# A change to a kernel

A Trainium2 kernel in Tile. Each change is traced through the code before it is run; then its result is given, and at the end why.

## The inputs

From the reference program:

~~~python
kernel_name = 'mk_gps_d4_gnn_r8_0fbc34'
~~~

The reference program's inputs, by name, type and shape:

~~~text
x: float32 [1250, 512]
src: int32 [20000]
dst: int32 [20000]
L0_gnn_W: float32 [512, 512]
L0_gnn_b: float32 [512]
L0_mix_ln1_g: float32 [2, 512]
L0_mix_ln1_b: float32 [2, 512]
L0_mix_ln2_g: float32 [2, 512]
L0_mix_ln2_b: float32 [2, 512]
L0_mix_Wq: float32 [2, 512, 512]
L0_mix_bq: float32 [2, 512]
L0_mix_Wk: float32 [2, 512, 512]
L0_mix_bk: float32 [2, 512]
L0_mix_Wv: float32 [2, 512, 512]
L0_mix_bv: float32 [2, 512]
L0_mix_Wo: float32 [2, 512, 512]
L0_mix_bo: float32 [2, 512]
L0_mix_proj: float32 [2, 256, 64]
L0_mix_W1: float32 [2, 512, 2048]
L0_mix_b1: float32 [2, 2048]
L0_mix_W2: float32 [2, 2048, 512]
L0_mix_b2: float32 [2, 512]
L0_ffn_gate_w: float32 [8, 512]
L0_ffn_w1: float32 [8, 512, 128]
L0_ffn_b1: float32 [8, 128]
L0_ffn_w2: float32 [8, 128, 512]
L0_ffn_b2: float32 [8, 512]
L0_ffn_sw1: float32 [512, 512]
L0_ffn_sb1: float32 [512]
L0_ffn_sw2: float32 [512, 512]
L0_ffn_sb2: float32 [512]
L1_gnn_W_l: float32 [512, 512]
L1_gnn_b_l: float32 [512]
L1_gnn_W_r: float32 [512, 512]
L1_gnn_gamma: float32 [512]
L1_gnn_beta: float32 [512]
L1_mix_norm_w: float32 [1, 1, 512]
L1_mix_w_qkv: float32 [512, 1536]
L1_mix_mem_kv: float32 [2, 8, 64, 8]
L1_mix_w_out: float32 [512, 512]
L1_mix_b_out: float32 [512]
L1_mix_out_norm_w: float32 [1, 1, 512]
L1_ffn_gw1: float32 [512, 256]
L1_ffn_gb1: float32 [256]
L1_ffn_gw2: float32 [256, 8]
L1_ffn_gb2: float32 [8]
L1_ffn_we1: float32 [8, 512, 1024]
L1_ffn_be1: float32 [8, 1024]
L1_ffn_we2: float32 [8, 1024, 512]
L1_ffn_be2: float32 [8, 512]
L2_gnn_W1: float32 [512, 512]
L2_gnn_b1: float32 [512]
L2_gnn_W2: float32 [512, 512]
L2_gnn_b2: float32 [512]
L2_mix_Wqkv: float32 [1536, 512]
L2_mix_Wout: float32 [512, 512]
L2_mix_bout: float32 [512]
L2_ffn_gate_w: float32 [512, 8]
L2_ffn_w1: float32 [8, 512, 256]
L2_ffn_w2: float32 [8, 256, 256]
L2_ffn_w3: float32 [8, 256, 512]
L2_ffn_n1: float32 [8, 256]
L2_ffn_n2: float32 [8, 256]
L3_gnn_W: float32 [512, 512]
L3_gnn_b: float32 [512]
L3_mix_W_v: float32 [512, 512]
L3_mix_W_theta: float32 [512, 512]
L3_ffn_gate_w: float32 [8, 512]
L3_ffn_w1: float32 [8, 512, 256]
L3_ffn_b1: float32 [8, 256]
L3_ffn_w2: float32 [8, 256, 512]
L3_ffn_b2: float32 [8, 512]
~~~

## The kernel

This version passes the check below. Parts that the changes do not touch are left out, as marked.

~~~python
from contextlib import ExitStack
import concourse.bass as bass
import concourse.tile as tile
from concourse import mybir
from concourse._compat import with_exitstack
from concourse.masks import make_identity
F32 = mybir.dt.float32
F16 = mybir.dt.float16
BF16 = mybir.dt.bfloat16
I32 = mybir.dt.int32
AF = mybir.ActivationFunctionType
OP = mybir.AluOpType
AX = mybir.AxisListType
T = 1250
D = 512
P = 128
NT, TP = 10, 125
NC = D // P
CH = [(0, 500), (500, 500), (1000, 250)]
H, C = 8, 64
E = 8
NB = 256
NE = 20000
EC = NE // TP
NMEM = 8
SL = 128
# ... lines 27 to 32 stand in the diff
    ("L0_ffn_b1", 8), ("L0_ffn_sb1", 4),
    ("L1_gnn_b_l", 4), ("L1_gnn_gamma", 4), ("L1_gnn_beta", 4),
    ("L1_mix_norm_w", 4), ("L1_ffn_gb1", 2), ("L1_ffn_be1", 64),
    ("L2_gnn_b1", 4), ("L2_ffn_n1", 16), ("L2_ffn_n2", 16), ("L3_ffn_b1", 16),
# ... lines 37 to 43 left out
def gps_d4_kernel(ctx: ExitStack, tc: tile.TileContext, a: dict, out: bass.AP):
# ... lines 45 to 49 left out
    wpool = ctx.enter_context(tc.tile_pool(name="wpool", bufs=3))
    dram = ctx.enter_context(tc.tile_pool(name="dram", bufs=1, space=bass.MemoryType.DRAM))
# ... lines 52 to 75 left out
    nc.gpsimd.iota(rev, pattern=[[0, NT], [-1, E]], base=E, channel_multiplier=0,
# ... lines 77 to 80 left out
    nc.gpsimd.affine_select(tri, onesh, pattern=[[1, TP]], base=-1, channel_multiplier=-1,
                            compare_op=OP.is_ge, fill=0.0)
    upto = const.tile([TP, E, E], F32, name="upto")
    nc.gpsimd.affine_select(upto, ones[:TP, :E * E].rearrange("p (a b) -> p a b", b=E),
                            pattern=[[1, E], [-1, E]], base=0, channel_multiplier=0,
                            compare_op=OP.is_ge, fill=0.0)
    def whole(name, shape, dt, pattern, base=0, mult=0):
        t = const.tile(shape, dt, name=name)
        nc.gpsimd.iota(t, pattern=pattern, base=base, channel_multiplier=mult,
# ... lines 90 to 93 left out
    for k in range(2):
        nc.gpsimd.iota(tokid[:, 0, k, :], pattern=[[1, NT]], base=0, channel_multiplier=0,
                       allow_small_or_imprecise_dtypes=True)
        nc.gpsimd.iota(tokid[:, 1, k, :], pattern=[[0, NT]], base=0, channel_multiplier=1,
                       allow_small_or_imprecise_dtypes=True)
    ks = const.tile([TP, 15], F32, name="ks")
    loadi = const.tile([1, NLOAD], F32, name="loadi")
    for o, pattern, base in ((ks[:, 0:10], [[SL, 10]], 0), (ks[:, 10:15], [[2 * SL, 5]], SL),
                             (loadi[:, :NPAIR], [[2, NPAIR]], 0),
                             (loadi[:, NPAIR:], [[1, NLOAD - NPAIR]], 2 * NPAIR)):
        nc.gpsimd.iota(o, pattern=pattern, base=base, channel_multiplier=0,
# ... lines 105 to 115 left out
    def bank():
        return psum.tile([P, 512], F32, tag="ps", name="ps")
# ... lines 118 to 132 left out
    def fea(c):
        return slice(c * P, (c + 1) * P)
    def mm(o, pairs):
        n = len(pairs)
        for i, (l, r) in enumerate(pairs):
            nc.tensor.matmul(o, l, r, start=(i == 0), stop=(i == n - 1))
    def transposed(src):
        ps = bank()
        for c in range(NC):
            nc.tensor.transpose(ps[:, tok(c)], src[:, fea(c)], ident[:TP, :TP])
        return ps[:, :NC * TP].rearrange("p (c t) -> p c t", t=TP)
    def ln_stats(src):
# ... lines 145 to 150 left out
        nc.scalar.activation(rstd, mv[:, :, 1], AF.Sqrt, bias=eps5[:TP])
# ... lines 152 to 156 left out
    def ln_one(o, src, t):
# ... lines 158 to 161 left out
        nc.scalar.activation(mv[:, 2:3], mv[:, 1:2], AF.Sqrt, bias=eps5[:TP])
# ... lines 163 to 186 left out
    def ln_rows(pool, rows, then):
        xT = trn(pool, "xnT")
        for t in range(NT):
# ... lines 190 to 193 left out
            nc.scalar.activation(mv[:, 2:3], mv[:, 1:2], AF.Sqrt, bias=eps5[:TP])
# ... lines 195 to 205 left out
        nc.vector.tensor_tensor(dst, ps, dst, op=OP.add)
# ... lines 207 to 210 left out
    def top2(sc):
        r = []
        for i in range(2):
# ... lines 214 to 218 left out
            first = S.small.tile([TP, NT], F32, tag="first", name="first")
            nc.vector.tensor_reduce(first, eq, AX.X, OP.max)
            oh = S.small.tile([TP, NT, E], F32, tag=f"oh{i}", name=f"oh{i}")
            nc.vector.tensor_tensor(oh, rev, bc(first, E), op=OP.is_equal)
# ... lines 223 to 228 left out
    def softmax8(lg):
        m = S.small.tile([TP, NT], F32, tag="sm", name="sm")
        nc.vector.tensor_reduce(m, lg, AX.X, OP.max)
        s = S.small.tile([TP, NT, E], F32, tag="sc", name="sc")
        nc.vector.tensor_tensor(s, lg, bc(m, E), op=OP.subtract)
# ... lines 234 to 236 left out
        nc.vector.tensor_tensor(s, s, bc(m, E), op=OP.mult)
        return s
    def combine(m1, oh1, m2, oh2, soft):
        w1 = S.small.tile([TP, NT], F32, tag="w1", name="w1")
        w2 = S.small.tile([TP, NT], F32, tag="w2", name="w2")
        if soft:
            nc.vector.tensor_tensor(w2, m2, m1, op=OP.subtract)
            nc.scalar.activation(w2, w2, AF.Exp)
            nc.vector.tensor_scalar(w1, w2, 1.0, None, op0=OP.add)
            nc.vector.reciprocal(w1, w1)
            nc.vector.tensor_tensor(w2, w2, w1, op=OP.mult)
        else:
# ... lines 249 to 252 left out
            nc.vector.tensor_tensor(w1, m1, s, op=OP.mult)
            nc.vector.tensor_tensor(w2, m2, s, op=OP.mult)
        comb = S.small.tile([TP, NT, E], F32, tag="comb", name="comb")
        nc.vector.tensor_tensor(comb, oh1, bc(w1, E), op=OP.mult)
        c2 = S.small.tile([TP, NT, E], F32, tag="c2", name="c2")
        nc.vector.tensor_tensor(c2, oh2, bc(w2, E), op=OP.mult)
        nc.vector.tensor_tensor(comb, comb, c2, op=OP.add)
        return comb, w1, w2
    def place(tmp, n_, oh1, oh2, w1, w2):
        def sm(name, shape, dt=F32):
            return (S.small if name in ("r_idx", "r_w", "r_exi") else tmp).tile(shape, dt, tag=name, name=name, bufs=1)
        v = nc.vector
        m = sm("r_m", [TP, NT + 1, E], BF16)
        v.tensor_tensor(m[:, :NT, :], oh1, oh2, op=OP.add)
        v.memset(m[:, NT, :], 0.0)
        ps = bank()
# ... lines 269 to 273 left out
        rank = sm("r_rank", [TP, NT + 1, E])
        v.tensor_copy(rank, ps[:TP, :w].rearrange("p (t e) -> p t e", e=E))
        le = sm("r_le", [TP, E, 15])
        v.tensor_tensor(le, ks[:, None, :].to_broadcast([TP, E, 15]), bc(rank[:, NT, :], 15), op=OP.is_lt)
        n = sm("r_n", [TP, 2, E])
# ... lines 279 to 281 left out
        pm = sm("r_pm", [TP, 2, E, E])
        for k in range(2):
            v.tensor_tensor(pm[:, k, :, :], upto, n[:, k:k + 1, :].to_broadcast([TP, E, E]), op=OP.mult)
        end = sm("r_end", [TP, 2, E])
        v.tensor_reduce(end, pm, AX.X, OP.add)
        base = sm("r_base", [TP, 1])
        v.tensor_scalar(base, end[:, 1, E - 1:E], 2.0, 2.0 * NPAIR, op0=OP.mult, op1=OP.max)
        th = sm("r_th", [1, 2, E])
        v.tensor_scalar(th[:, 0, :], end[:1, 0, :], base[:1, :], None, op0=OP.add)
        v.tensor_scalar(th[:, 1, :], end[:1, 1, :], 2.0, None, op0=OP.mult)
        le2 = sm("r_le2", [1, NLOAD, 2 * E])
        v.tensor_tensor(le2, bc(loadi, 2 * E), th.rearrange("p k e -> p (k e)")[:, None, :]
                        .to_broadcast([1, NLOAD, 2 * E]), op=OP.is_ge)
        ex = sm("r_ex", [1, NLOAD])
        v.tensor_reduce(ex, le2, AX.X, OP.add)
# ... lines 297 to 304 stand in the diff
        v.tensor_scalar(q[:, 1, :], n[:, 1, :], 2.0 * SL, None, op0=OP.mult)
        v.tensor_tensor(q[:, 2, :], end[:, 0, :], n[:, 0, :], op=OP.subtract)
        v.scalar_tensor_tensor(q[:, 2, :], end[:, 1, :], -2.0, q[:, 2, :], op0=OP.mult, op1=OP.add)
        v.tensor_scalar(q[:, 2, :], q[:, 2, :], base, float(SL), op0=OP.add, op1=OP.mult)
        def q_(k):
            return q[:, k:k + 1, :].to_broadcast([TP, NT, E])
        single = sm("r_single", [TP, NT, E])
        v.tensor_tensor(single, rank[:, :NT, :], q_(1), op=OP.is_ge)
        v.tensor_tensor(single, single, q_(2), op=OP.mult)
        slot = sm("r_slot", [TP, NT, E])
        v.tensor_tensor(slot, rank[:, :NT, :], q_(0), op=OP.add)
        v.tensor_tensor(slot, slot, single, op=OP.add)
        own = sm("r_own", [TP, 2, NT, E])
        v.tensor_tensor(own[:, 0], oh1, slot, op=OP.mult)
        v.tensor_tensor(own[:, 1], oh2, slot, op=OP.mult)
        slf = sm("r_slf", [TP, 2, NT])
# ... lines 321 to 323 left out
        ln = sm("r_ln", [TP, 2 * NT], I32)
        v.tensor_scalar(ln, sl, SL - 1, None, op0=OP.bitwise_and)
        ti = sm("r_ti", [TP, 2 * NT], I32)
        v.tensor_scalar(ti, sl, 7, None, op0=OP.logical_shift_right)
        lnh = sm("r_lnh", [TP, 2, 2 * NT], BF16)
        v.tensor_copy(lnh[:, 0, :], ln)
        v.tensor_copy(lnh[:, 1, :], ti)
        ohl = sm("r_ohl", [TP, 2 * NT, SL], BF16)
        v.tensor_tensor(ohl, bc(lnh[:, 0, :], SL), lanes[:, None, :].to_broadcast([TP, 2 * NT, SL]), op=OP.is_equal)
        oht = sm("r_oht", [TP, 3, 2 * NT, NTI], BF16)
        v.tensor_tensor(oht[:, 0], bc(lnh[:, 1, :], NTI), lanes[:, None, :NTI].to_broadcast([TP, 2 * NT, NTI]),
                        op=OP.is_equal)
        for k in range(2):
            v.tensor_tensor(oht[:, 1 + k], oht[:, 0], bc(tokid[:, k].rearrange("p k t -> p (k t)"), NTI), op=OP.mult)
        ps = bank()
        mm(ps[:, :2 * NTI].rearrange("p (k i) -> p k i", k=2), [(ohl[:, j, :], oht[:, 1:, j, :]) for j in range(2 * NT)])
        got = sm("r_got", [SL, 2, NTI])
        v.tensor_copy(got, ps[:, :2 * NTI].rearrange("p (k i) -> p k i", k=2))
        idf = sm("r_idf", [SL, NTI])
        v.scalar_tensor_tensor(idf, got[:, 0, :], float(TP), got[:, 1, :], op0=OP.mult, op1=OP.add)
        idx = sm("r_idx", [SL, NTI], I32)
        v.tensor_copy(idx, idf)
        def weights():
            rest = sm("r_rest", [TP, 2, NT])
            v.tensor_copy(rest[:, 0, :], w1)
            v.tensor_copy(rest[:, 1, :], w2)
            piece = sm("r_piece", [TP, 3, 2, NT], BF16)
# ... lines 351 to 354 left out
            ohw = sm("r_ohw", [TP, 3, 2 * NT, NTI], BF16)
            for k in range(3):
                v.tensor_tensor(ohw[:, k], oht[:, 0], bc(piece[:, k].rearrange("p k t -> p (k t)"), NTI), op=OP.mult)
            ps = bank()
            mm(ps[:, :3 * NTI].rearrange("p (k i) -> p k i", k=3),
               [(ohl[:, j, :], ohw[:, :, j, :]) for j in range(2 * NT)])
            w = sm("r_w", [SL, NTI])
# ... lines 362 to 375 stand in the diff
            w = self.weights(e, len(self.got))
            xg = []
            for t in tiles:
                g = self.pool.tile([SL, D], F32, tag="xg", name="xg", bufs=self.bufs)
                nc.gpsimd.indirect_dma_start(g, None, self.rows,
                                             bass.IndirectOffsetOnAxis(ap=self.idx[:, t:t + 1], axis=0))
                xg.append(g)
            self.got.append((tiles, w, xg))
# ... lines 384 to 393 stand in the diff
            ps = bank()
            for c in range(NC):
                nc.tensor.transpose(ps[:, fea(c)], g[:, fea(c)], ident)
            nc.vector.tensor_copy(xgT[:, :, j * SL:(j + 1) * SL], ps.rearrange("p (c s) -> p c s", c=NC))
        return xgT
    def put(pool, ps, i, yd, scale):
        y = pool.tile([SL, D], F32, tag="y", name="y", bufs=3)
        nc.scalar.mul(y, ps, scale)
        nc.scalar.dma_start(yd[i * SL:(i + 1) * SL, :], y)
    yds = [dram.tile([NTI * SL, D], F32, name=f"yd{n}") for n in range(3)]
    slots = [const.tile([TP, 2 * NT], I32, name=f"slots{n}") for n in range(3)]
    def arrive(pool, n, yd, t):
        for k in range(2):
            y = pool.tile([TP, D], F32, tag=f"came{k}", name=f"came{k}", bufs=2)
            nc.gpsimd.indirect_dma_start(y, None, yd,
                                         bass.IndirectOffsetOnAxis(ap=slots[n][:, k * NT + t:k * NT + t + 1], axis=0))
            nc.vector.tensor_tensor(x[:, t, :], x[:, t, :], y, op=OP.add)
    def gate_logits(xT, gw, kc=NC):
        ps = bank()
# ... lines 413 to 420 left out
        def tile(self, xT, t):
            mm(self.ps[:TP, t * E:(t + 1) * E], [(xT[:, c, tok(t)], self.gw[:, c, :]) for c in range(self.kc)])
# ... lines 423 to 445 left out
    def ffn_unit(pool, xT, w1, w2, act, b1, finish):
        for c0, cn in CH:
            hT = pool.tile([P, NC, 500], F32, tag="hT", name="hT", bufs=2)
            for f in range(NC):
                ps = bank()
                mm(ps[:, :cn], [(w1[:, c, fea(f)], xT[:, c, c0:c0 + cn]) for c in range(NC)])
                nc.scalar.activation(hT[:, f, :cn], ps[:, :cn], act, bias=b1(f))
            for t, o in tiles_of(c0, cn):
                finish(t, hT, slice(o, o + TP), w2)
    def plain_finish(dst):
        def f(t, hT, at, w2):
            ps = bank()
            mm(ps[:TP, :], [(hT[:, k, at], w2[:, k, :]) for k in range(NC)])
# ... lines 459 to 468 left out
    adj = dram.tile([T * T + P, 1], F32, name="adj")
    class Graph:
        def __init__(self, pool, first, x):
            self.pool = pool
            self.next = 0
            nc.vector.tensor_scalar(first, x[:, 7:, :].rearrange("p t d -> p (t d)")[:, :T], 3e38, 0.0,
                                    op0=OP.is_gt, op1=OP.is_lt)
            for t in range(NT):
                move(nc.gpsimd, adj[t * TP * T:(t + 1) * TP * T, :].rearrange("(p d) o -> p (d o)", d=T), first)
            nc.gpsimd.dma_start(adj[T * T:T * T + TP, :], first[:, 0:1])
            self.count = pool.tile([TP, EC], F32, name="count")
            self.cell = pool.tile([TP, EC], I32, name="cell")
        def start(self, z):
            pool = self.pool
            with tc.tile_pool(name="edges", bufs=1) as ep:
                half = EC // 2
                ei = ep.tile([half, 2, 2, TP], I32, name="ei")
                for k, n in enumerate(("src", "dst")):
                    nc.sync.dma_start(ei[:, k, :, :], a[n].rearrange("(p c e) -> p c e", c=2, e=TP))
                kf = ep.tile([half, 2, TP], F32, name="kf")
                nc.vector.tensor_scalar(kf, ei[:, 0], float(T), None, op0=OP.mult)
                nc.vector.tensor_tensor(kf, kf, ei[:, 1], op=OP.add)
                self.keys = dram.tile([EC, TP], F32, name="keys")
                nc.sync.dma_start(self.keys.rearrange("(p c) e -> p (c e)", c=2), kf.rearrange("p c e -> p (c e)"))
                self.key = pool.tile([TP, EC], F32, name="key")
                ps = bank()
                for c in range(2):
                    nc.tensor.transpose(ps[:TP, c * half:(c + 1) * half], kf[:, c, :], ident[:half, :half])
                nc.vector.tensor_copy(self.key.rearrange("p (h c) -> p c h", c=2),
                                      ps[:TP, :EC].rearrange("p (c h) -> p c h", c=2))
            self.waste = pool.tile([TP, 1], F32, name="waste")
            nc.gpsimd.iota(self.waste, pattern=[[0, 1]], base=T * T, channel_multiplier=1,
                           allow_small_or_imprecise_dtypes=True)
            self.off = pool.tile([TP, EC], F32, name="off")
            nc.vector.tensor_scalar(self.off, self.key, self.waste, None, op0=OP.subtract)
            self.mask = pool.tile([TP, TP], F32, name="mask")
            nc.gpsimd.affine_select(self.mask, ones[:TP, :TP], pattern=[[1, TP]], base=0,
                                    channel_multiplier=-1, compare_op=OP.is_ge, fill=128.0)
            no = self.pool.tile([TP, TP], F32, name="no")
            nc.vector.tensor_scalar(no, z[:, :TP], 3e38, 0.0, op0=OP.is_gt, op1=OP.is_lt)
            nc.vector.tensor_tensor(self.mask, self.mask, no, op=OP.add)
        def add(self):
# ... lines 511 to 525 left out
            m = pool.tile([TP, EG], F32, tag="first", name="first", bufs=2)
# ... lines 527 to 555 left out
    def inv_sqrt_deg(deg):
        r = S.small.tile([TP, NT], F32, tag="dis", name="dis")
        nc.scalar.activation(r, deg, AF.Sqrt, bias=ones[:TP, 0:1])
# ... lines 559 to 561 left out
        ps = bank()
        mm(ps[:TP, :], [(AT[:, s, tok(d)], src[:, s, :]) for s in range(NT)])
        return ps[:TP, :]
    def gained(xT, t, ps, gb):
        g, b, k = gb
        for c in range(NC):
            if c % 2:
                nc.scalar.activation(xT[:, c, tok(t)], ps[:, c, :], AF.Identity, bias=col(b, k + c), scale=col(g, k + c))
# ... lines 570 to 572 left out
    def l0_front(pool, x0, xn, hs):
# ... lines 574 to 577 left out
        before = None
        for t in range(NT + 1):
            if t < NT:
                mv = ln_one(xn[:, t, :], x0, t)
                r = S.small.tile([TP, 2], F32, tag="r2", name="r2", bufs=4)
                nc.vector.tensor_tensor(r[:, 0:1], mv[:, 2:3], mv[:, 2:3], op=OP.mult)
                nc.scalar.activation(r[:, 1:2], mv[:, 1:2], AF.Sqrt, bias=eps5[:TP], scale=r[:, 0:1])
# ... lines 585 to 598 left out
    def l0_gnn(hs, xn):
# ... lines 600 to 602 left out
        for t in range(NT):
# ... lines 604 to 606 left out
            nc.scalar.activation(u, u, AF.Relu, scale=dis[:, t:t + 1])
# ... lines 608 to 611 left out
    def l0_attention(pool, i, xm, yT=None, aside=lambda: None):
# ... lines 613 to 619 left out
        def proj_T(w, c, c0, cn, o, b):
            ps = bank()
            mm(ps[:, :cn], [(w[:, k, fea(c)], yT[:, k, c0:c0 + cn]) for k in range(NC)])
            nc.vector.tensor_scalar(o, ps[:, :cn], col(b, 4 * i + c), NORM, op0=OP.add, op1=OP.mult)
        with tc.tile_pool(name=f"kv{i}", bufs=1) as kp:
# ... lines 625 to 655 left out
            def dashes(kT, low, t0):
                ex = kp.tile([TP, 2, 2, NB], F32, tag="ex", name="ex", bufs=7)
                ps = [bank() for _ in range(2)]
# ... lines 659 to 662 left out
                for j in range(2):
                    nc.vector.tensor_reduce(low[:, j, t0:t0 + 2], ps[j][:TP, :].rearrange("p (u m) -> p u m", u=2),
                                            AX.X, OP.max, negate=True)
                    for u in range(2):
                        nc.scalar.activation(ex[:, j, u, :], ps[j][:TP, u * NB:(u + 1) * NB], AF.Exp,
                                             bias=low[:, j, t0 + u:t0 + u + 1])
                return ex
# ... lines 670 to 690 left out
            class Context:
# ... lines 692 to 700 left out
                def end(self):
# ... lines 702 to 715 left out
            for c in range(NC):
                low = S.small.tile([TP, 2, NT], F32, tag="low", name="low")
                ex = []
# ... lines 719 to 734 left out
        with tc.tile_pool(name=f"q{i}", bufs=1) as qp:
# ... lines 736 to 799 left out
    def l0_mlp(pool, i, xm):
        yT = ln_T(pool, xm, ("L0_mix_ln2_g", "L0_mix_ln2_b", 4 * i))
        add_row(xm, row_bc(a["L0_mix_b2"][i]), nc.vector)
        with tc.tile_pool(name=f"mlp{i}", bufs=1) as mp:
            for u in range(4):
                w1 = load_w(a["L0_mix_W1"][i][:, u * D:(u + 1) * D])
                w2 = load_w(a["L0_mix_W2"][i][u * D:(u + 1) * D, :])
                ffn_unit(mp, yT, w1, w2, AF.Gelu, lambda f: col("L0_mix_b1", 16 * i + 4 * u + f),
                         plain_finish(xm))
    def layer0_mixers():
# ... lines 810 to 812 left out
        with tc.tile_pool(name="l0a", bufs=1) as pool:
            xn = nat(pool, "xn")
            hs = nat(pool, "hs")
            with tc.tile_pool(name="l0n", bufs=1) as lp:
# ... lines 817 to 838 left out
    def layer0_ffn():
        with tc.tile_pool(name="l0b", bufs=1) as pool:
# ... lines 841 to 850 left out
            comb, _, _ = combine(*top2(softmax8(lg)), soft=False)
            add_row(x, row_bc(a["L0_ffn_sb2"]))
            add_expert_bias(comb, a["L0_ffn_b2"])
            for g in range(2):
                w1 = wpool.tile([P, NC, D], F32, tag="w", name="w")
                for e in range(4):
                    nc.sync.dma_start(w1[:, :, fea(e)], a["L0_ffn_w1"][4 * g + e].rearrange("(c p) f -> p c f", p=P))
                w2 = load_w(a["L0_ffn_w2"][4 * g:4 * g + 4].rearrange("e f h -> (e f) h"))
# ... lines 859 to 866 left out
    class LinearAttention:
        def __init__(self, pool, xT, scale, rs=None, mem=None):
# ... lines 869 to 892 left out
        def out(self, pool, wq, use):
            before = None
            for t in range(NT + 1):
                q = self.q_start(pool, t, wq) if t < NT else None
                if before is not None:
                    use(t - 1, self.q_end(pool, before))
# ... lines 899 to 906 left out
        def v_mem(self):
# ... lines 908 to 910 left out
            for c in range(NC):
                nc.tensor.transpose(ps[:NMEM, fea(c)], mvT[:, c, :], ident)
            self.mv = S.small.tile([NMEM, D], F32, tag="mvn", name="mvn", bufs=1)
            nc.scalar.copy(self.mv, ps[:NMEM, :])
        def k_start(self, kp, c, wk, row):
            nk = T if self.mem is None else T + NMEM
            kT = kp.tile([P, T + NMEM], F32, tag="kT", name="kT", bufs=2)
            for c0, cn in CH:
                ps = bank()
                mm(ps[:, :cn], [(wk[:, k, fea(c)], self.xT[:, k, c0:c0 + cn]) for k in range(NC)])
# ... lines 921 to 928 left out
            nc.scalar.activation(kT[:, :nk], kT[:, :nk], AF.Exp, bias=m[:, 0:1], accum_out=m[:, 1:2])
            nc.vector.reciprocal(m[:, 1:2], m[:, 1:2])
            if self.scale != 1.0:
                nc.vector.tensor_scalar(m[:, 1:2], m[:, 1:2], self.scale, None, op0=OP.mult)
            return kT, m
        def k_end(self, kp, c, kT, m, v, wo):
            kn = kp.tile([TP, NT, P], F32, tag="kn", name="kn", bufs=1)
            for t0 in range(0, NT, 4):
                k = min(4, NT - t0)
                ps = bank()
                for j in range(k):
                    nc.tensor.transpose(ps[:TP, fea(j)], kT[:, tok(t0 + j)], ident)
                copy(kn[:, t0:t0 + k, :], ps[:TP, :k * P].rearrange("p (t d) -> p t d", d=P))
            pairs = [(v[:, t, fea(c)], kn[:, t, :]) for t in range(NT)]
            if self.mem is not None:
# ... lines 944 to 947 left out
                pairs.append((self.mv[:, fea(c)], km))
# ... lines 949 to 958 left out
        def keys(self, kp, wk, row, v, wo):
            last = None
            for c in range(NC):
                k = self.k_start(kp, c, wk, row)
                if c:
                    self.k_end(kp, c - 1, *last, v, wo)
                last = k
            self.k_end(kp, NC - 1, *last, v, wo)
    SQD = 512.0 ** 0.5
    def layer1_mixers():
        scales = dram.tile([T, 1], F32, name="scales")
        with tc.tile_pool(name="l1x", bufs=1) as pool:
# ... lines 971 to 984 left out
            for t in range(NT):
                mv = ln_one(xn[:, t, :], x, t)
                n = S.small.tile([TP, 1], F32, tag="norm", name="norm", bufs=3)
                nc.scalar.activation(n, mv[:, 1:2], AF.Sqrt, scale=float(D))
# ... lines 989 to 996 left out
            with tc.tile_pool(name="l1k", bufs=1) as kp:
# ... lines 998 to 1003 left out
            for f in range(NC):
                for c0, cn in CH:
                    ps = bank()
                    mm(ps[:, :cn], [(xn[:, s, fea(f)], AT[:, s, c0:c0 + cn]) for s in range(NT)])
                    nc.vector.tensor_tensor(mT[:, f, c0:c0 + cn], ps[:, :cn], inv_in[:, c0:c0 + cn], op=OP.mult)
            hT = pool.tile([P, NC, T], F32, tag="n1", name="hT")
            for f in range(NC):
                st = S.small.tile([P, 5, 6], F32, tag="bst", name="bst")
                for c0, cn in CH:
                    ps = bank()
                    mm(ps[:, :cn], [(wr[:, c, fea(f)], xnT[:, c, c0:c0 + cn]) for c in range(NC)]
                       + [(wl[:, c, fea(f)], mT[:, c, c0:c0 + cn]) for c in range(NC)])
                    nc.scalar.activation(hT[:, f, c0:c0 + cn], ps[:, :cn], AF.Identity, bias=col("L1_gnn_b_l", f))
                    for k in range(c0 // 250, (c0 + cn) // 250):
                        nc.vector.bn_stats(st[:, k, :], hT[:, f, k * 250:(k + 1) * 250])
# ... lines 1019 to 1021 left out
                nc.scalar.activation(g[:, 0:1], mv[:, 1:2], AF.Sqrt, bias=eps5)
# ... lines 1023 to 1026 left out
                nc.scalar.activation(hT[:, f, :], hT[:, f, :], AF.Relu, bias=g[:, 1:2], scale=g[:, 0:1])
# ... lines 1028 to 1030 left out
            def turned_back(t):
                ps = bank()
                for c in range(NC):
                    nc.tensor.transpose(ps[:TP, fea(c)], hT[:, c, tok(t)], ident)
                add_to(x[:, t, :], ps[:TP, :])
            def use(t, rows):
                y = op.tile([TP, D], F32, tag="y", name="y", bufs=3)
                nc.vector.tensor_tensor(y, rows, b[:TP, :], op=OP.add)
                z = S.small.tile([TP, D], F32, tag="z", name="z")
                n = S.small.tile([TP, 1], F32, tag="norm", name="norm", bufs=3)
                nc.scalar.activation(z, y, AF.Square, accum_out=n)
                nc.scalar.activation(n, n, AF.Sqrt)
                nc.vector.tensor_scalar(n, n, 1e-12, None, op0=OP.max)
                nc.vector.reciprocal(n, n)
                nc.vector.scalar_tensor_tensor(y, y, n, ow[:TP, :], op0=OP.mult, op1=OP.mult)
                nc.gpsimd.tensor_tensor(x[:, t, :], x[:, t, :], y, op=OP.add)
                turned_back(t)
            with tc.tile_pool(name="l1o", bufs=1) as op:
                att.out(op, wq, use)
    def layer1_ffn():
        KH = 8
        rows = dram.tile([T, D], F32, name="rows1")
        with tc.tile_pool(name="l1o", bufs=1) as op:
            c0 = COL["L1_ffn_be1"]
            late = []
            def weights(e, n):
# ... lines 1057 to 1061 left out
                b1 = op.tile([P, KH], F32, tag="b1", name="b1", bufs=3)
                nc.sync.dma_start(b1, a["cols"][:, bass.ds(e * KH + c0, KH)])
# ... lines 1064 to 1066 left out
                return w[0:2], b1, w[2:4]
            with tc.tile_pool(name="l1b", bufs=1) as pool:
# ... lines 1069 to 1072 left out
                def then(xT, t):
                    for q0, cn in CH:
                        if q0 + cn != (t + 1) * TP:
                            continue
                        for f in range(2):
                            ps = bank()
                            mm(ps[:, :cn], [(w[:, c, fea(f)], xT[:, c, q0:q0 + cn]) for c in range(NC)])
                            nc.scalar.activation(gT[:, f, q0:q0 + cn], ps[:, :cn], AF.Relu, bias=col("L1_ffn_gb1", f))
                        for t, _ in tiles_of(q0, cn):
# ... lines 1082 to 1087 left out
                idx, exi, slot_weights = place(pool, 0, oh1, oh2, cw1, cw2)
                experts = Experts(op, rows, idx, exi, weights, ahead=1, bufs=5)
                experts.start()
                wsl = slot_weights()
# ... lines 1092 to 1109 stand in the diff
            xnT = trn(pool, "xnT")
            wv, wk = (load_w(a["L2_mix_Wqkv"][:, k * D:(k + 1) * D]) for k in (2, 1))
            wo = load_w(a["L2_mix_Wout"])
            att = LinearAttention(pool, xnT, 1.0)
            v = nat(pool, "n2")
            for t in range(NT):
                arrive(pool, 0, yds[0], t)
                ln_one(xn[:, t, :], x, t)
                nc.scalar.copy(xnT[:, :, tok(t)], transposed(xn[:, t, :]))
                att.v_tile(v, t, wv)
            row = S.small.tile([P, D], F32, tag="bias", name="bias", bufs=1)
            r1, r2 = row_bc(a["L2_mix_bout"]), row_bc(a["L2_gnn_b2"])
            nc.gpsimd.tensor_tensor(row, r1, r2, op=OP.add)
            add_row(x, row)
            wq = load_w(a["L2_mix_Wqkv"][:, :D])
            w1, w2 = load_w(a["L2_gnn_W1"]), load_w(a["L2_gnn_W2"])
            with tc.tile_pool(name="l2k", bufs=1) as kp:
                att.keys(kp, wk, None, v, wo)
            with tc.tile_pool(name="l2o", bufs=1) as op:
                att.out(op, wq, lambda t, rows: add_to(x[:, t, :], rows))
            sT = pool.tile([P, NC, T], F32, tag="n2", name="sT")
            for f in range(NC):
                for c0, cn in CH:
                    ps = bank()
                    mm(ps[:, :cn], [(xn[:, s, fea(f)], AT[:, s, c0:c0 + cn]) for s in range(NT)])
                    nc.vector.tensor_tensor(sT[:, f, c0:c0 + cn], ps[:, :cn], xnT[:, f, c0:c0 + cn], op=OP.add)
            with tc.tile_pool(name="l2g", bufs=1) as gp:
                ffn_unit(gp, sT, w1, w2, AF.Relu, lambda f: col("L2_gnn_b1", f), plain_finish(x))
    def rsqrt(pool, v, tag):
# ... lines 1139 to 1141 left out
        nc.vector.tensor_scalar(h.bitcast(I32), v.bitcast(I32), 1, None, op0=OP.logical_shift_right)
        nc.vector.tensor_scalar(r.bitcast(I32), h.bitcast(I32), -1.0, float(0x5f3759df), op0=OP.mult, op1=OP.add)
        for _ in range(3):
            nc.vector.tensor_tensor(h, r, r, op=OP.mult)
            nc.vector.tensor_tensor(h, h, v, op=OP.mult)
            nc.vector.tensor_scalar(h, h, -0.5, 1.5, op0=OP.mult, op1=OP.add)
            nc.vector.tensor_tensor(r, r, h, op=OP.mult)
# ... lines 1149 to 1156 stand in the diff
                n = op.tile([P, 2], F32, tag=tag, name=tag, bufs=4)
                nc.sync.dma_start(n, a["cols"][:, bass.ds(e * 2 + COL[name], 2)])
                return n
            class Half:
# ... lines 1161 to 1168 left out
            def weights1(e, n):
                w1 = half1().rearrange("p (c n) -> p c n", c=NC)
                nc.sync.dma_start(w1, a["L2_ffn_w1"][bass.ds(e, 1), :, :].rearrange("o (c p) h -> p (o c) h", p=P))
                return w1
            with tc.tile_pool(name="l2b", bufs=1) as pool:
# ... lines 1174 to 1177 left out
                idx, exi, slot_weights = place(pool, 1, oh1, oh2, cw1, cw2)
                experts = Experts(op, rows, idx, exi, weights1)
                experts.start()
                wsl = slot_weights()
            with tc.tile_pool(name="l2e", bufs=1) as pool:
                def expert(i):
                    return nc.sync.value_load(exi[0:1, i:i + 1], min_val=0, max_val=E - 1)
                def square(h, ss):
                    z = pool.tile([SL, DH], F32, tag="z", name="z", bufs=2)
                    nc.scalar.activation(z, h, AF.Square, accum_out=ss)
                def turned(h, r, o, n):
                    ps = bank()
                    for j in range(n):
                        nc.vector.tensor_scalar(h[:, o + j, :], h[:, o + j, :], r[:, o + j:o + j + 1], None, op0=OP.mult)
                        for k in range(2):
                            nc.tensor.transpose(ps[:, (k * n + j) * SL:(k * n + j + 1) * SL], h[:, o + j, fea(k)], ident)
                    return ps[:, :2 * n * SL].rearrange("p (k s) -> p k s", k=2)
                class Group:
                    def __init__(self, loads):
                        self.loads = loads
                    def means(self, ss, tag):
                        nc.vector.tensor_scalar(ss, ss, 1.0 / DH, 1e-6, op0=OP.mult, op1=OP.add)
                        return rsqrt(pool, ss, tag)
                    def first(self, source):
                        self.h1 = pool.tile([SL, GT, DH], F32, tag="h1", name="h1", bufs=2)
                        ss = pool.tile([SL, GT], F32, tag="s1", name="s1", bufs=2)
                        self.at, o = [], 0
                        for _ in self.loads:
                            tiles, w1, xg = next(source)
                            n = len(tiles)
                            xgT = by_feature(pool, xg)
                            ps = bank()
                            for j in range(n):
                                mm(ps[:, j * DH:(j + 1) * DH], [(xgT[:, c, j * SL:(j + 1) * SL], w1[:, c, :]) for c in range(NC)])
                            nc.scalar.activation(self.h1[:, o:o + n, :], ps[:, :n * DH].rearrange("p (j d) -> p j d", d=DH),
                                                 AF.Gelu)
                            for j in range(o, o + n):
                                square(self.h1[:, j, :], ss[:, j:j + 1])
                            self.at.append((o, tiles))
                            o += n
                        self.r1 = self.means(ss, "r1")
                    def second(self):
                        self.h1T = pool.tile([P, 2, GT * SL], F32, tag="h1T", name="h1T", bufs=2)
                        self.h2 = pool.tile([SL, GT, DH], F32, tag="h2", name="h2", bufs=2)
                        ss = pool.tile([SL, GT], F32, tag="s2", name="s2", bufs=2)
                        for i, (o, tiles) in zip(self.loads, self.at):
                            n = len(tiles)
                            e = expert(i)
                            w2 = op.tile([P, 2, DH], F32, tag="w2", name="w2", bufs=4)
                            nc.sync.dma_start(w2, a["L2_ffn_w2"][bass.ds(e, 1), :, :].rearrange("o (c p) h -> p (o c) h", p=P))
                            n1 = cols_of(e, "L2_ffn_n1", "n1")
                            pt = turned(self.h1, self.r1, o, n)
                            for k in range(2):
                                nc.vector.tensor_scalar(self.h1T[:, k, o * SL:(o + n) * SL], pt[:, k, :], n1[:, k:k + 1], None,
                                                        op0=OP.mult)
                            ps = bank()
                            for j in range(n):
                                mm(ps[:, j * DH:(j + 1) * DH],
                                   [(self.h1T[:, k, (o + j) * SL:(o + j + 1) * SL], w2[:, k, :]) for k in range(2)])
                            nc.scalar.activation(self.h2[:, o:o + n, :], ps[:, :n * DH].rearrange("p (j d) -> p j d", d=DH),
                                                 AF.Gelu)
                            for j in range(o, o + n):
                                square(self.h2[:, j, :], ss[:, j:j + 1])
                        self.r2 = self.means(ss, "r2")
                    def third(self):
                        for i, (o, tiles) in zip(self.loads, self.at):
                            n = len(tiles)
                            e = expert(i)
                            w3 = half3().rearrange("p (c n) -> p c n", c=2)
                            nc.sync.dma_start(w3, a["L2_ffn_w3"][bass.ds(e, 1), :, :].rearrange("o (c p) h -> p (o c) h", p=P))
                            n2 = cols_of(e, "L2_ffn_n2", "n2")
                            pt = turned(self.h2, self.r2, o, n)
                            sT = pool.tile([P, 2, 2 * SL], F32, tag="sT", name="sT", bufs=3)
                            for k in range(2):
                                nc.vector.scalar_tensor_tensor(sT[:, k, :n * SL], pt[:, k, :], n2[:, k:k + 1],
                                                               self.h1T[:, k, o * SL:(o + n) * SL], op0=OP.mult, op1=OP.add)
                            for j, t in enumerate(tiles):
# ... lines 1255 to 1271 stand in the diff
            dis = inv_sqrt_deg(degI)
            w = load_w(a["L3_gnn_W"])
            wv = load_w(a["L3_mix_W_v"])
            wt = load_w(a["L3_mix_W_theta"])
            b = row_bc(a["L3_gnn_b"])
            sums = [bank() for _ in range(NC)]
            for t in range(NT):
                arrive(pool, 1, yds[1], t)
                ln_one(xn[:, t, :], x, t)
                nc.scalar.copy(xnT[:, :, tok(t)], transposed(xn[:, t, :]))
                for c in range(NC):
                    nc.tensor.matmul(sums[c][:, c * P:], xn[:, t, fea(c)], xn[:, t, c * P:],
                                     start=(t == 0), stop=(t == NT - 1))
                ps = bank()
# ... lines 1286 to 1290 left out
            for c in range(1, NC):
                ps = bank()
                for k in range(c):
                    nc.tensor.transpose(ps[:, fea(k)], gram[:, k, fea(c)], ident)
# ... lines 1295 to 1305 left out
            for c in range(NC):
                ps = bank()
                mm(ps, [(gram[:, k, fea(c)], wv[:, k, :]) for k in range(NC)])
# ... lines 1309 to 1319 left out
            for c in range(NC):
                ps = bank()
                mm(ps, [(wt[:, k, fea(c)], half[:, k, :]) for k in range(NC)])
# ... lines 1323 to 1329 left out
    def layer3_ffn():
        DF = 256
        rows = dram.tile([T, D], F32, name="rows3")
        with tc.tile_pool(name="l3o", bufs=1) as op:
            def weights(e, n):
                w = wpool.tile([P, NC, D], F32, tag="w", name="w").rearrange("p c n -> p (c n)")
                w1 = w[:, :NC * DF].rearrange("p (c n) -> p c n", c=NC)
                w2 = w[:, NC * DF:].rearrange("p (c n) -> p c n", c=2)
                b1 = op.tile([P, 2], F32, tag="b1", name="b1", bufs=3)
                nc.sync.dma_start(w1, a["L3_ffn_w1"][bass.ds(e, 1), :, :].rearrange("o (c p) f -> p (o c) f", p=P))
                nc.sync.dma_start(b1, a["cols"][:, bass.ds(e * 2 + COL["L3_ffn_b1"], 2)])
                nc.sync.dma_start(w2, a["L3_ffn_w2"][bass.ds(e, 1), :, :].rearrange("o (k p) d -> p (o k) d", p=P))
                return w1, b1, w2
            with tc.tile_pool(name="l3b", bufs=1) as pool:
# ... lines 1344 to 1347 left out
                idx, exi, slot_weights = place(pool, 2, oh1, oh2, cw1, cw2)
                experts = Experts(op, rows, idx, exi, weights)
                experts.start()
# ... lines 1351 to 1368 stand in the diff
                    move(nc.sync, out[tok(t), :], x[:, t, :])
    for stage in (layer0_mixers, layer0_ffn, layer1_mixers, layer1_ffn,
                  layer2_mixers, layer2_ffn, layer3_mixers, layer3_ffn):
        with tc.tile_pool(name="small", bufs=2) as S.small:
            stage()
_TURNED = ["L0_gnn_W", "L0_ffn_gate_w", "L1_gnn_W_l", "L1_gnn_W_r", "L2_mix_Wqkv", "L2_mix_Wout",
           "L3_mix_W_v", "L3_mix_W_theta", "L3_ffn_gate_w"]
def _layout(inputs):
    import numpy as np
    given = {k: np.asarray(v) for k, v in inputs.items()}
    packed = {n for n, _ in COLS}
    arrays = {k: np.ascontiguousarray(v.T if k in _TURNED else v) for k, v in given.items() if k not in packed}
    arrays["L0_mix_proj"] = np.ascontiguousarray(given["L0_mix_proj"].transpose(0, 2, 1))
    arrays["cols"] = np.ascontiguousarray(
        np.concatenate([given[n].reshape(-1, P) for n, _ in COLS], axis=0).T)
# ... lines 1384 to 1400 left out
~~~

## The check

Each version is built for the chip and then run in the instruction-level simulator with its race detector on. The run must end, and the outputs must be finite and agree with the reference within bounds. A version can fail by a data race, a semaphore race, a deadlock, NaN or inf, wrong values, a read of memory that it has not written, or a refusal by the build. The simulator fills memory that was never written with NaN and refuses most reads of bytes that still belong to an earlier tile. Tile gives a tile its slot at its first write; tiles of one tag take their slots in the order in which the code first writes them, while other ready work may be reordered; a deadlock over slots is found when the kernel is built.

## Change 1, to the kernel above

~~~diff
--- before.py
+++ after.py
@@ -27,6 +27,7 @@
 NTI = 27
 NPAIR = 9
 NLOAD = 18
+RARE = 3
 COLS = [
     ("L0_mix_ln1_g", 8), ("L0_mix_ln1_b", 8), ("L0_mix_ln2_g", 8), ("L0_mix_ln2_b", 8),
     ("L0_mix_bq", 8), ("L0_mix_bk", 8), ("L0_mix_b1", 32),
@@ -297,8 +298,9 @@
         ge = sm("r_ge", [1, NLOAD])
         v.tensor_scalar(ge, loadi, base[:1, :], -float(E), op0=OP.is_ge, op1=OP.mult)
         v.tensor_tensor(ex, ex, ge, op=OP.add)
-        exi = sm("r_exi", [1, NLOAD], I32)
-        v.tensor_scalar(exi, ex, float(E - 1), None, op0=OP.min)
+        exi = sm("r_exi", [1, NLOAD + 1], I32)
+        v.tensor_scalar(exi[:, :NLOAD], ex, float(E - 1), None, op0=OP.min)
+        v.tensor_scalar(exi[:, NLOAD:], end[:1, 0, E - 1:E], base[:1, :], None, op0=OP.add)
         q = sm("r_q", [TP, 3, E])
         v.tensor_tensor(q[:, 0, :], end[:, 1, :], n[:, 1, :], op=OP.subtract)
         v.tensor_scalar(q[:, 0, :], q[:, 0, :], 2.0 * SL, None, op0=OP.mult)
@@ -362,14 +364,17 @@
             v.tensor_reduce(w, ps[:, :3 * NTI].rearrange("p (k i) -> p i k", k=3), AX.X, OP.add)
             return w
         return idx, exi, weights
-    LOADS = [l for k in range(NPAIR) for l in ((k, (2 * k, 2 * k + 1)), (NPAIR + k, (2 * NPAIR + k,)))]
+    LOADS = ([l for k in range(NPAIR) for l in ((k, (2 * k, 2 * k + 1)), (NPAIR + k, (2 * NPAIR + k,)))
+              if l[0] < NLOAD - RARE] + [(k, (NPAIR + k,)) for k in range(NLOAD - RARE, NLOAD)])
+    OFTEN = NLOAD - RARE
     class Experts:
         def __init__(self, pool, rows, idx, exi, weights, ahead=2, bufs=6):
             self.pool, self.rows, self.idx, self.exi = pool, rows, idx, exi
             self.weights, self.ahead, self.bufs = weights, ahead, bufs
             self.got = []
+            self.most = OFTEN
         def fetch(self):
-            if len(self.got) == NLOAD:
+            if len(self.got) == self.most:
                 return
             i, tiles = LOADS[len(self.got)]
             e = nc.sync.value_load(self.exi[0:1, i:i + 1], min_val=0, max_val=E - 1)
@@ -384,10 +389,17 @@
         def start(self):
             for _ in range(self.ahead):
                 self.fetch()
-        def __iter__(self):
-            for n in range(NLOAD):
+        def each(self, first, last):
+            for n in range(first, last):
                 self.fetch()
                 yield self.got[n]
+        def run(self, use):
+            use(range(OFTEN), self.each(0, OFTEN))
+            used = nc.values_load(self.exi[0:1, NLOAD:NLOAD + 1], min_val=2 * NPAIR, max_val=NTI)
+            with tc.If(used > NTI - RARE):
+                self.most = NLOAD
+                self.start()
+                use(range(OFTEN, NLOAD), self.each(OFTEN, NLOAD))
     def by_feature(pool, xg):
         xgT = pool.tile([P, NC, 2 * SL], F32, tag="xgT", name="xgT", bufs=2)
         for j, g in enumerate(xg):
@@ -1092,18 +1104,20 @@
                 add_expert_bias(comb, a["L1_ffn_be2"], pool)
             with tc.tile_pool(name="l1e", bufs=1) as pool:
                 late.append(pool)
-                for tiles, (w1, b1, w2), xg in experts:
-                    xgT = by_feature(pool, xg)
-                    ns = len(tiles) * SL
-                    hT = [pool.tile([P, NC, 2 * SL], F32, tag=f"hT{u}", name=f"hT{u}", bufs=2) for u in range(2)]
-                    for f in range(KH):
-                        ps = bank()
-                        mm(ps[:, :ns], [(w1[f // NC][:, c, fea(f % NC)], xgT[:, c, :ns]) for c in range(NC)])
-                        nc.scalar.activation(hT[f // NC][:, f % NC, :ns], ps[:, :ns], AF.Gelu, bias=b1[:, f:f + 1])
-                    for j, t in enumerate(tiles):
-                        ps = bank()
-                        mm(ps, [(hT[k // NC][:, k % NC, j * SL:(j + 1) * SL], w2[k // NC][:, k % NC, :]) for k in range(KH)])
-                        put(pool, ps, t, yds[0], wsl[:, t:t + 1])
+                def use(_, loads):
+                    for tiles, (w1, b1, w2), xg in loads:
+                        xgT = by_feature(pool, xg)
+                        ns = len(tiles) * SL
+                        hT = [pool.tile([P, NC, 2 * SL], F32, tag=f"hT{u}", name=f"hT{u}", bufs=2) for u in range(2)]
+                        for f in range(KH):
+                            ps = bank()
+                            mm(ps[:, :ns], [(w1[f // NC][:, c, fea(f % NC)], xgT[:, c, :ns]) for c in range(NC)])
+                            nc.scalar.activation(hT[f // NC][:, f % NC, :ns], ps[:, :ns], AF.Gelu, bias=b1[:, f:f + 1])
+                        for j, t in enumerate(tiles):
+                            ps = bank()
+                            mm(ps, [(hT[k // NC][:, k % NC, j * SL:(j + 1) * SL], w2[k // NC][:, k % NC, :]) for k in range(KH)])
+                            put(pool, ps, t, yds[0], wsl[:, t:t + 1])
+                experts.run(use)
     def layer2_mixers():
         with tc.tile_pool(name="l2x", bufs=1) as pool:
             xn = nat(pool, "n1")
@@ -1149,8 +1163,7 @@
         return r
     def layer2_ffn():
         DH = 256
-        GL = 6
-        GT = 3 * GL // 2
+        GT = 9
         rows = dram.tile([T, D], F32, name="rows2")
         with tc.tile_pool(name="l2o", bufs=1) as op:
             def cols_of(e, name, tag):
@@ -1255,17 +1268,19 @@
                                 ps = bank()
                                 mm(ps, [(sT[:, k, j * SL:(j + 1) * SL], w3[:, k, :]) for k in range(2)])
                                 put(pool, ps, t, yds[1], wsl[:, t:t + 1])
-                source = iter(experts)
-                g = [Group([LOADS[n][0] for n in range(k, k + GL)]) for k in range(0, NLOAD, GL)]
-                g[0].first(source)
-                g[1].first(source)
-                g[0].second()
-                g[2].first(source)
-                g[1].second()
-                g[0].third()
-                g[2].second()
-                g[1].third()
-                g[2].third()
+                def use(loads, source):
+                    n = len(loads) // 3
+                    g = [Group([LOADS[k][0] for k in loads[i * n:(i + 1) * n]]) for i in range(3)]
+                    g[0].first(source)
+                    g[1].first(source)
+                    g[0].second()
+                    g[2].first(source)
+                    g[1].second()
+                    g[0].third()
+                    g[2].second()
+                    g[1].third()
+                    g[2].third()
+                experts.run(use)
     def layer3_mixers():
         with tc.tile_pool(name="l3a", bufs=1) as pool:
             xn, xnT, hs = nat(pool, "xn"), trn(pool, "xnT"), nat(pool, "hs")
@@ -1351,18 +1366,20 @@
                 wsl = slot_weights()
                 add_expert_bias(comb, a["L3_ffn_b2"], pool)
             with tc.tile_pool(name="l3e", bufs=1) as pool:
-                for tiles, (w1, b1, w2), xg in experts:
-                    xgT = by_feature(pool, xg)
-                    ns = len(tiles) * SL
-                    hT = pool.tile([P, 2, 2 * SL], F32, tag="hT", name="hT", bufs=3)
-                    for f in range(2):
-                        ps = bank()
-                        mm(ps[:, :ns], [(w1[:, c, fea(f)], xgT[:, c, :ns]) for c in range(NC)])
-                        nc.scalar.activation(hT[:, f, :ns], ps[:, :ns], AF.Gelu_apprx_tanh, bias=b1[:, f:f + 1])
-                    for j, t in enumerate(tiles):
-                        ps = bank()
-                        mm(ps, [(hT[:, k, j * SL:(j + 1) * SL], w2[:, k, :]) for k in range(2)])
-                        put(pool, ps, t, yds[2], wsl[:, t:t + 1])
+                def use(_, loads):
+                    for tiles, (w1, b1, w2), xg in loads:
+                        xgT = by_feature(pool, xg)
+                        ns = len(tiles) * SL
+                        hT = pool.tile([P, 2, 2 * SL], F32, tag="hT", name="hT", bufs=3)
+                        for f in range(2):
+                            ps = bank()
+                            mm(ps[:, :ns], [(w1[:, c, fea(f)], xgT[:, c, :ns]) for c in range(NC)])
+                            nc.scalar.activation(hT[:, f, :ns], ps[:, :ns], AF.Gelu_apprx_tanh, bias=b1[:, f:f + 1])
+                        for j, t in enumerate(tiles):
+                            ps = bank()
+                            mm(ps, [(hT[:, k, j * SL:(j + 1) * SL], w2[:, k, :]) for k in range(2)])
+                            put(pool, ps, t, yds[2], wsl[:, t:t + 1])
+                experts.run(use)
             with tc.tile_pool(name="take", bufs=1) as pool:
                 for t in range(NT):
                     arrive(pool, 2, yds[2], t)
~~~

### Trace

1. Hunks in order.
 - Constant `RARE = 3`.
 - `place`: `exi` grows to [1, 19]; column 18 takes `end[:1, 0, E-1:E] + base`.
 - `LOADS` is reordered, `OFTEN = 15`, `fetch` is capped by `self.most`, `__iter__` becomes `each`, and `run` adds `values_load` and a `tc.If`.
 - `layer1_ffn`: loop body moved into `use`; tags `xgT`, `hT0/1`, `y`, `ps`, `xg`, `w`.
 - `layer2_ffn`: `GT = 9`, groups of `len(loads) // 3` loads; tags `h1`, `h2`, `h1T`, `s1`, `s2`, and the `Half` users of `w`.
 - `layer3_ffn`: loop body moved into `use`.

2. `exi`. `v.tensor_scalar(exi[:, :NLOAD], ...)` writes columns 0..17, and the second line writes column 18. Its operands are [1,1] slices of `end` and `base`, both on partition 0 in SBUF and both written earlier. The value is an integer in F32, written to I32. All 19 columns are written before any load.

3. Does the value count the used tiles? `base` = max(2·pairs, 18), and `th[:, 0, :]` adds the running single count to it, compared with tile numbers 18..26 in `loadi`. So `end[0, 7] + base` is one past the last used tile. With `used > 24` the branch covers tiles 24, 25 and 26. With `used <= 24` no assignment lands in them, and `arrive` gathers only rows named by `slots`. Unwritten rows of `yd` are therefore not gathered. This closes.

4. `LOADS` by hand. For k=0..5 it yields (k, pair) and (9+k, single), 12 entries. For k=6,7,8 only the pair passes `l[0] < 15`. That makes 15 entries. Then come loads 15, 16, 17 with tiles 24, 25, 26. Total 18 loads; tiles 6·3 + 3·2 + 3 = 27. All tiles appear once.

5. `fetch` trips, ahead=2. `start` gives got=2; n=0 gives 3; n=12 gives 15; n=13 and 14 return at the cap. In the branch, `start` gives 17, n=15 gives 18, and the last two return. Every `self.got[n]` exists. With ahead=1 in layer 1: 1, 2, ..., 15, then 16, and n=15 gives 17. This closes too.

6. The `If`. Tile schedules its contents as a unit. `self.weights`, `idx` and `exi` were made before it, and `wsl` too. The moved bodies of layers 1 and 3 have no operand that spans loads, and their `hT[..., :ns]` writes match their reads at `j * SL`. No unwritten byte is read there.

7. `Half` in layer 2. Its body is left out. If each holder hands out two halves per `w` tile, 15 calls leave one half open for the branch. Could that exhaust three slots? After the 15th `half1` call the open tile keeps one slot, and `half3` tiles rotate through two. In the branch the held tiles are the two open ones, leaving one slot: the tile of calls 17 and 18 is last read in `g[2].first`, before `half3` call 17 needs a new tile in `g[1].third`. With slots taken from a free pool this order has no cycle. The hidden class prevents full certainty.

8. Group sizes in layer 2. Outside the branch `n = 15 // 3 = 5`.
 - g[0], positions 0..4: pair, single, pair, single, pair = 8 tiles.
 - g[1], positions 5..9: single, pair, single, pair, single = 7 tiles.
 - g[2], positions 10..14: pair, single, pair, pair, pair = 9 tiles.
 None exceeds `GT = 9`, so no write goes out of bounds. Before the change each group of 6 loads held 3 pairs and 3 singles, exactly 9 tiles.

9. Who writes all of `ss`? In `first`, `ss = pool.tile([SL, GT], ...)` has 9 columns. The only writes are `square(self.h1[:, j, :], ss[:, j:j + 1])` for j in `range(o, o + n)`. For g[0] that is columns 0..7. Then `self.r1 = self.means(ss, "r1")` runs `nc.vector.tensor_scalar(ss, ss, 1.0 / DH, 1e-6, ...)` over the whole tile. Column 8 is read with no write under that tile. Does any line fill it first? No memset or slice stands between the allocation and `means`, all of which is printed. The suspicion holds.

10. What do those bytes hold? g[0] is the first user of its `s1` slot, so no earlier `ss` filled column 8. Pool `l2e` opens after `l2b` closed, in SBUF used by many earlier pools, so the bytes most likely belong to an earlier tile, and the simulator refuses that read. If the place was never written, it holds the NaN fill, and it is a read of unwritten memory. g[1] repeats this with columns 7 and 8, and `second` repeats it with `s2`. In the branch the groups have one tile each, leaving 8 columns unwritten.

11. Do consumers use the bad columns? `turned` takes `r[:, o + j:o + j + 1]` only for real tiles, so the values would never spread to an output. The read itself remains, on every schedule and for every input.

12. `h1`, `h2` and `h1T` are also partly filled, but their reads use `[:, j, :]`, `o + j`, or `o * SL:(o + n) * SL`, all within the written ranges. Their two slots: g[2].first takes a third `h1` after `g[0].second` has read the first; `h1T` and `h2` of g[2] come after `g[0].third`. No cycle.

13. Weighing. The read of unwritten `ss` columns in `means` of g[0] is certain. The half-open `w` tile is a possible build deadlock only if slots were bound to strict rotation, which the printed lines do not show. The expected outcome is a build that succeeds and a run that stops in layer 2 on the read of column 8 of `ss`, more likely reported as stale or unwritten bytes than as a NaN.

Verdict before the run: it reads memory that it has not written, or goes out of bounds (chance of passing: 4 in 100).

### Result

The version read memory that it had not written, or went out of bounds.

~~~text
RuntimeError: Attempt to read data for sbuf tensor s1_12844 (id: 1379) accessed memory that's potentially conflicting with
  - xnT_12433 (line 131, id: 1300)
~~~

## Trying a fix

Steps 9 and 10 found this: `s1_12844` (id 1379) is `ss` in `first`; `xnT_12433` (line 131, id 1300) is the earlier tile behind its unfilled columns. Every column that `means` reads needs a write before it. A memset supplies it and leaves `rsqrt`'s shapes alone; `s2` needs the same.

~~~diff
--- before.py
+++ after.py
@@ -1215,4 +1215,5 @@
                         self.h1 = pool.tile([SL, GT, DH], F32, tag="h1", name="h1", bufs=2)
                         ss = pool.tile([SL, GT], F32, tag="s1", name="s1", bufs=2)
+                        nc.vector.memset(ss, 0.0)
                         self.at, o = [], 0
                         for _ in self.loads:
@@ -1234,4 +1235,5 @@
                         self.h2 = pool.tile([SL, GT, DH], F32, tag="h2", name="h2", bufs=2)
                         ss = pool.tile([SL, GT], F32, tag="s2", name="s2", bufs=2)
+                        nc.vector.memset(ss, 0.0)
                         for i, (o, tiles) in zip(self.loads, self.at):
                             n = len(tiles)
~~~

Both memsets cover all nine columns before any `square`, whose `accum_out` then overwrites the real ones. Spare columns become 1e-6 in `means`, so `rsqrt` stays finite and nothing reads its result there. No tile or byte is added; each memset becomes the first write of `ss` and waits only for an older group's `means`. What remains is a later fault that the stop hid: the layer 3 body, or the gather from the partly written `yd`. Chance of passing: 83 in 100.

The patched version passed the check.

The run confirms the cause and the patch, which was not run on a chip. It cures the fault: all of `ss` is written before `means` reads it, at the price of two memsets a group, one in `first` and one in `second`. No part of the change is given up. The forecast's "waits only for an older group's `means`" is too narrow: the first user of a slot has no older group and waits for its bytes' earlier tiles. Neither memset was tested alone.

## Why change 1 failed

The rule comes from the check's statement: the simulator refuses most reads of bytes that still belong to an earlier tile, here even though the result is not used. The whole-tile `means` lines also stand in the passing kernel, where six loads per group always held exactly 9 tiles and so filled all of `ss`.

On a chip the stale columns would be harmless by the code: the printed `means` and `rsqrt` lines work element by element, and `turned` takes only `r[:, o + j:o + j + 1]` of real tiles. This is not run on a chip.

The trace in hindsight. The verdict before the run was right, and by the true cause. Steps 8 and 9 decided it, and both hold: 8, 7 and 9 tiles recount correctly against `GT = 9`. Step 10 left open what lay in the unwritten columns; the message settles that the bytes were an earlier tile's, not fresh memory. Step 7 rested on the left-out `Half` class and a guess about slots; the builds of the failing and the patched version ended without a slot deadlock. Step 3's closing on ungathered rows fits the patched version's pass, but no result says whether the `If` was taken, so the branch itself stays unproven.

To carry over. When a change regroups work so that a group can fill less than its fixed-size tile, compare the columns each group writes with every operation that still reads the whole fixed-size tile, even if the surplus results are never used.
